# A change to a kernel

A Trainium2 kernel in raw Bass. Each change is traced through the code before it is run; then its result is given, and at the end why.

## The inputs

From the reference program:

~~~python
kernel_name = 'mk_flamingo_gated_d4_seqx_r4_b9c0dd'
~~~

The reference program's inputs, by name, type and shape:

~~~text
x: float32 [4, 1024, 256]
ctx_768: float32 [4, 77, 192]
mask_BxS2_bk0: bool [4, 77]
g_xattn: float32 [4]
g_ffn: float32 [4]
L0_xattn_ln_x_g: float32 [192]
L0_xattn_ln_x_b: float32 [192]
L0_xattn_ln_l_g: float32 [256]
L0_xattn_ln_l_b: float32 [256]
L0_xattn_qn_g: float32 [64]
L0_xattn_kn_g: float32 [64]
L0_xattn_Wq: float32 [256, 256]
L0_xattn_Wkv: float32 [512, 192]
L0_xattn_Wlkv: float32 [512, 256]
L0_xattn_Wo: float32 [256, 256]
L0_xattn_bo: float32 [256]
L0_ffn_router_w: float32 [256, 8]
L0_ffn_router_b: float32 [8]
L0_ffn_expert_w: float32 [8, 256, 256]
L0_ffn_expert_b: float32 [8, 256]
L1_xattn_Wq: float32 [256, 256]
L1_xattn_bq: float32 [256]
L1_xattn_Wk: float32 [192, 256]
L1_xattn_bk: float32 [256]
L1_xattn_Wv: float32 [192, 256]
L1_xattn_bv: float32 [256]
L1_xattn_Wo: float32 [256, 256]
L1_xattn_bo: float32 [256]
L1_ffn_gate_w: float32 [256, 8]
L1_ffn_w1: float32 [8, 256, 128]
L1_ffn_w2: float32 [8, 128, 256]
L1_ffn_w3: float32 [8, 256, 128]
L2_xattn_Wq: float32 [256, 1024]
L2_xattn_Wkv: float32 [192, 2048]
L2_xattn_Wproj: float32 [1024, 256]
L2_xattn_bproj: float32 [256]
L2_ffn_kernel: float32 [256, 256]
L2_ffn_bias: float32 [256]
L2_ffn_a: float32 [256, 16]
L2_ffn_b: float32 [16, 256]
L3_xattn_Wq: float32 [256, 256]
L3_xattn_bq: float32 [256]
L3_xattn_Wk: float32 [192, 256]
L3_xattn_bk: float32 [256]
L3_xattn_Wv: float32 [192, 256]
L3_xattn_bv: float32 [256]
L3_xattn_W1: float32 [256, 512]
L3_xattn_b1: float32 [512]
L3_xattn_W2: float32 [512, 256]
L3_xattn_b2: float32 [256]
L3_ffn_router_w: float32 [8, 256]
L3_ffn_w1: float32 [8, 256, 1024]
L3_ffn_b1: float32 [8, 1024]
L3_ffn_w2: float32 [8, 1024, 256]
L3_ffn_b2: float32 [8, 256]
~~~

## The kernel

This version passes the check below. Parts that the changes do not touch are left out, as marked.

~~~python
from contextlib import ExitStack, contextmanager
import concourse.bass as bass
from concourse import mybir
F32 = mybir.dt.float32
BF16 = mybir.dt.bfloat16
U8 = mybir.dt.uint8
U32 = mybir.dt.uint32
ALU = mybir.AluOpType
ACT = mybir.ActivationFunctionType
AX = mybir.AxisListType
P = 128
B, S, D = 4, 1024, 256
T = S // P
DK = D // P
BLK = 512
NB = S // BLK
TB = BLK // P
M = 77
C = 192
C1 = C - P
E = 8
# ... lines 22 to 34 left out
EPS = 1e-5
# ... lines 36 to 44 left out
def flamingo_kernel(nc, a, out, upto=8):
    ctx = ExitStack()
    with ctx:
        named = []
        def sb(name, shape, dt=F32, stack=ctx):
            named.append(name)
            name = name if stack is ctx else f"{name}_{len(named)}"
            return stack.enter_context(nc.sbuf_tensor(name, shape, dt))
        def sem(name):
            return ctx.enter_context(nc.semaphore(name))
        psum = ctx.enter_context(nc.psum_tensor("psum", [P, 8 * 512], F32))
        def bank(i, n=512):
            return psum[:, 512 * i:512 * i + n]
# ... lines 58 to 70 left out
                def _(sp):
                    sp.sem_clear(range(old[0].num, old[-1].num + 1))
# ... lines 73 to 76 left out
        ident = sb("ident", [P, P])
# ... lines 78 to 82 left out
        tg = sb("tg", [P, 8])
        neg_half = sb("neg_half", [P, 16])
# ... lines 85 to 95 left out
        xn = sb("xn", [P, T, D])
        xT = sb("xT", [P, DK, S])
# ... lines 98 to 110 left out
        e0_b = wsb("e0_b", [E, D])
        w1_q = wsb("w1_q", [P, DK, D])
        w1_k = wsb("w1_k", [P, 2, D])
        w1_v = wsb("w1_v", [P, 2, D])
# ... lines 115 to 124 left out
        w3_q = wsb("w3_q", [P, DK, D])
        w3_k = wsb("w3_k", [P, 2, D])
        w3_v = wsb("w3_v", [P, 2, D])
# ... lines 128 to 130 left out
        def col(name, k=0):
            return cols[:, COLS[name] + k:COLS[name] + k + 1]
        def row(name):
            return rows[:, ROWS[name] * D:(ROWS[name] + 1) * D]
# ... lines 135 to 215 left out
            def _(act):
                loaded(act, "cols")
                act.activation(tg[:, :], cols[:, COLS["gates"]:COLS["gates"] + 8], ACT.Tanh).then_inc(tanhed, 1)
# ... lines 219 to 244 left out
        def tiles_of(c):
            return range(c * TB, (c + 1) * TB)
        def tok(t):
# ... lines 248 to 308 stand in the diff
                    loaded(pe, group)
                    def turn_tile(t):
                        if t >= 2:
                            pe.wait_ge(evac, per * (t - 1))
                        for k in range(chunks):
# ... lines 314 to 321 stand in the diff
                            pe.wait_ge(updated, t - 1)
                        for k in range(chunks):
# ... lines 324 to 332 stand in the diff
                        for i in range(per):
                            n = min(4, chunks - 4 * i)
# ... lines 335 to 348 stand in the diff
                    for t in range(T):
# ... lines 350 to 364 stand in the diff
        def probs(n):
            return xn[:, 2 * (n % NPT):2 * (n % NPT) + 2, :].rearrange("p t d -> p (t d)")
        def load_stage(b):
            with stage("load", 11) as (block, (xs, cs, ms, stated, added, powed, normed, masked, turned,
# ... lines 369 to 407 left out
                def _(pool):
                    pool.wait_ge(stated, 2)
                    pool.tensor_scalar(rs[:, 0:1], mv[:, 1:2], EPS, None, ALU.add).then_inc(added, 1)
                    pool.wait_ge(added, 1)
                    pool.tensor_tensor(rs[:, 1:2], rs[:, 0:1], neg_half[0:M, 0:1], ALU.pow).then_inc(powed, 1)
                @block.tensor
                def _(pe):
                    pe.wait_ge(cs, 16)
                    pe.transpose(bank(0, M), c_tok[:, 0:P], ident[0:M, 0:M])
                    pe.transpose(bank(1, M)[0:C1, :], c_tok[:, P:C], ident[0:M, 0:M]).then_inc(turned, 1)
                    pe.wait_ge(normed, 1)
                    pe.transpose(bank(2, M), c_nrm[:, 0:P], ident[0:M, 0:M])
                    pe.transpose(bank(3, M)[0:C1, :], c_nrm[:, P:C], ident[0:M, 0:M]).then_inc(turned, 1)
                @block.scalar
                def _(act):
# ... lines 423 to 426 left out
                    act.activation(cnT[:, 0, :], bank(2, M), ACT.Identity, bias=col("ln_x_b", 0),
                                   scale=col("ln_x_g", 0)).then_inc(evac, 1)
                    act.activation(cnT[0:C1, 1, :], bank(3, M)[0:C1, :], ACT.Identity,
                                   bias=col("ln_x_b", 1)[0:C1, :], scale=col("ln_x_g", 1)[0:C1, :]).then_inc(evac, 1)
        NK0 = T + 1
        KEYS0 = S + M
# ... lines 433 to 440 stand in the diff
                fl = sb("fl", [P, NK0, 2 * H0], stack=tmp)
                ri = sb("ri", [P, NK0, 2 * H0], stack=tmp)
# ... lines 443 to 551 left out
                def _(pool):
# ... lines 553 to 555 left out
                    for j in range(NK0):
                        n = key_rows(j)
                        h = 0 if j < T else H0
                        pool.wait_ge(summed, j + 1)
                        pool.tensor_scalar(fl[0:n, j, h:], ss[0:n, j, h:], 1.0 / DH0, 1e-16, ALU.mult,
                                           ALU.max).then_inc(floored, 1)
# ... lines 562 to 567 stand in the diff
                mx = sb("mx", [P, 2, TB], stack=tmp)
# ... lines 569 to 684 left out
        def chained(dve, step):
            count = [0]
            def chain(op):
                count[0] += 1
                op.then_inc(step, 1)
                dve.wait_ge(step, count[0])
# ... lines 691 to 698 stand in the diff
                wt = sb("wt", [P, T, E], stack=tmp)
                s1 = sb("s1", [P, 5, T], stack=tmp)
                wT = sb("wT", [E, T, P], stack=tmp)
                PAIRS = E // 2
                NBK = 5
                @block.tensor
                def _(pe):
                    loaded(pe, "e0")
                    for t in range(T):
                        for k in range(DK):
# ... lines 709 to 714 stand in the diff
                            if n >= NBK:
                                pe.wait_ge(added, 2 * (n - NBK + 1))
                            for k in range(DK):
# ... lines 718 to 735 stand in the diff
                    act.activation(ex[:, :, :], lg[:, :, :], ACT.Exp).then_inc(exped, 1)
                    act.wait_ge(turned, 1)
                    act.activation(wT[:, 0:TB, :], bank(5)[0:E, :].rearrange("p (t q) -> p t q", q=P),
# ... lines 739 to 744 stand in the diff
                    total, inverse, best, order, gate = (s1[:, i, :] for i in range(5))
                    dve.wait_ge(logged, 1)
# ... lines 747 to 759 left out
                    for t in range(T):
                        for e in range(E):
                            n = t * E + e
                            dve.wait_ge(mm_done, n // 2 + 1)
                            if e:
                                dve.wait_ge(added, n)
# ... lines 766 to 778 stand in the diff
                one2 = sb("one2", [P, T, E], stack=tmp)
                wt = sb("wt", [P, T, E], stack=tmp)
# ... lines 781 to 787 left out
                def _(pe):
# ... lines 789 to 809 left out
                    def down_pair(n):
# ... lines 811 to 817 left out
                        mm.then_inc(down, 1)
                    for n in range(N + 3):
                        if n < N:
                            up(n)
                        if 2 <= n < N + 2:
# ... lines 823 to 828 stand in the diff
                    act.activation(ex[:, :, :], lg[:, :, :], ACT.Exp).then_inc(exped, 1)
                    act.wait_ge(weighted, 1)
                    def evacuate(n):
                        act.wait_ge(turned, n + 1)
# ... lines 833 to 836 left out
                    for n in range(N + 2):
                        if n < N:
                            t, p = divmod(n, PAIRS)
                            act.wait_ge(up_done, n + 1)
                            if n >= 2:
                                act.wait_ge(gated_h, n - 1)
                            for i in range(2):
                                e = 2 * p + i
                                act.activation(sl[:, n % 2, i, :], bank(n % 3)[:, i * D:i * D + P], ACT.Silu,
# ... lines 846 to 851 stand in the diff
                    total, inverse, best, order, gate = (s1[:, i, :] for i in range(5))
                    dve.wait_ge(logged, 1)
                    chain(dve.tensor_copy(lg[:, :, :], bank(7, T * E).rearrange("p (t e) -> p t e", e=E)))
                    chain(dve.tensor_reduce(total, lg[:, :, :], AX.X, ALU.max))
                    dve.tensor_tensor(lg[:, :, :], lg[:, :, :], over(total), ALU.subtract).then_inc(centred, 1)
# ... lines 857 to 865 left out
                    dve.tensor_tensor(wt[:, :, :], one1[:, :, :], over(inverse), ALU.mult).then_inc(weighted, 1)
                    dve.wait_ge(weighted, 1)
                    def update(t):
# ... lines 869 to 874 stand in the diff
                        if n >= 2:
                            dve.wait_ge(turned, n - 1)
# ... lines 877 to 882 left out
                        op.then_inc(gated_h, 1)
                        if n >= PAIRS + 2 and n % PAIRS == 2:
# ... lines 885 to 892 stand in the diff
                    loaded(pe, group)
                    for g in range(G):
                        for kc, r in enumerate((P, C1 + 1)):
# ... lines 896 to 914 left out
                def _(act):
                    for i in range(G * NB):
                        g, c = divmod(i, NB)
                        act.wait_ge(q_done, i + 1)
                        act.activation(qT[:, g, blk(c)], bank(i % 2), ACT.Identity,
                                       bias=col(bq, g)).then_inc(q_evac, 1)
# ... lines 921 to 942 left out
                def _(pool):
                    for g in range(G):
                        pool.tensor_copy(vbig[:, :, g, DH1::DH1 + 1], head_of_row[:, :, :])
                    for i in range(G * NB):
# ... lines 947 to 952 stand in the diff
                HALF = GM // 2
# ... lines 954 to 986 left out
                def _(act):
                    for c in range(NB):
                        act.wait_ge(turned, c + 1)
                        act.activation(shift[:, blk(c)], bank(6 + c)[0:H1, :], ACT.Copy,
                                       scale=-1.0).then_inc(shifted, 1)
# ... lines 992 to 1056 left out
        def clipped_attend_stage(name, qT, kbd, vbig, shift, o_tok):
            with stage(name, 7) as (block, (sdone, clipped, shifted, edone, pv, recd, ok)), ExitStack() as tmp:
# ... lines 1059 to 1108 left out
                def _(dve):
# ... lines 1110 to 1129 left out
                    for n in range(total):
# ... lines 1131 to 1138 left out
                        if n >= len(CH) + 3 and (n - 3) % len(CH) == 0:
                            normalise((n - 3) // len(CH) - 1)
                    subtract(total - 1)
# ... lines 1142 to 1148 stand in the diff
                    for j in range(KC2):
                        for kc, r in enumerate((P, C1)):
                            mm = pe.matmul(bank(j // 4)[:, (j % 4) * M:(j % 4 + 1) * M], w2_kv[0:r, kc, tok(j)],
                                           ctxT[0:r, kc, :], start=(kc == 0), stop=(kc == 1))
                    mm.then_inc(k_done, 1)
# ... lines 1154 to 1160 left out
                def _(act):
                    act.wait_ge(k_done, 1)
                    for i in range(2):
                        for p in range(2):
                            r = slice(DH2 * p, DH2 * (p + 1))
                            act.activation(kT[r, 8 * i + p:8 * i + 8:2, :],
                                           bank(i, 4 * M)[r, :].rearrange("p (j m) -> p j m", m=M),
                                           ACT.Copy).then_inc(k_evac, 1)
# ... lines 1169 to 1178 left out
                def _(pool):
                    pool.memset(v_aug[:, :, :], 1.0).then_inc(cleared, 1)
                    pool.memset(xn[:, :, :], 0.0).then_inc(cleared, 1)
                    pool.wait_ge(cleared, 2)
                    pool.wait_ge(k_evac, 4)
                    for p in range(2):
# ... lines 1185 to 1194 stand in the diff
                oT = sb("oT2", [P, 2, KC2, P], stack=tmp)
                mx = sb("mx", [P, TB, 2], stack=tmp)
# ... lines 1197 to 1201 left out
                def _(pe):
# ... lines 1203 to 1283 left out
                    for u in range(UNITS):
# ... lines 1285 to 1292 left out
                            queries(u + 2)
                        if u + 1 < UNITS:
# ... lines 1295 to 1300 stand in the diff
                        act.wait_ge(q_done, u + 1)
                        if u >= 3:
                            act.wait_ge(sdone, 2 * (u - 2))
                            act.wait_ge(q_bf, u - 2)
# ... lines 1305 to 1320 left out
                    for u in range(UNITS):
# ... lines 1322 to 1330 left out
                        if u + 2 < UNITS:
                            queries(u + 2)
# ... lines 1333 to 1338 stand in the diff
                        pool.wait_ge(q_evac, u + 1)
# ... lines 1340 to 1345 stand in the diff
                        for i in range(2):
                            dve.wait_ge(scored, 2 * u + i + 1)
                            if u:
                                dve.wait_ge(turned, u)
# ... lines 1350 to 1369 left out
                    def update(c):
                        high_half(c * TB)
                        for t in tiles_of(c):
                            if t % TB + 1 < TB:
                                high_half(t + 1)
# ... lines 1375 to 1380 stand in the diff
                            largest(u + 1)
                        if u and u % KC2 == 0:
                            update(u // KC2 - 1)
                        outputs(u, 0)
# ... lines 1385 to 1391 stand in the diff
                    loaded(pe, "lora")
                    for c in range(NB):
# ... lines 1394 to 1397 left out
                    for t in range(T):
                        if t >= 4:
                            pe.wait_ge(updated, t - 3)
                        for k in range(DK):
                            pe.matmul(bank(2 + t % 4, D), xT[:, k, tok(t)], wq8[:, k, :], start=(k == 0), stop=False)
# ... lines 1403 to 1421 stand in the diff
                @block.tensor
                def _(pe):
# ... lines 1424 to 1429 left out
                    for c in range(NB):
# ... lines 1431 to 1440 left out
                        for t in tiles_of(c):
                            if t >= 2:
                                pe.wait_ge(updated, t - 1)
                            for m in range(HC):
# ... lines 1445 to 1450 stand in the diff
                        for k in range(DK):
                            act.wait_ge(turned, DK * c + k + 1)
                            act.activation(oT[:, k, blk(c)], bank(DK * c + k), ACT.Copy).then_inc(evac, 1)
                    for c in range(NB):
                        if c:
                            act.wait_ge(summed, TB * c)
                        for m in range(HC):
                            n = c * HC + m
# ... lines 1459 to 1470 stand in the diff
                lg = sb("lg", [P, T, E], stack=tmp)
                ex = sb("ex", [P, T, E], stack=tmp)
                onehot = sb("onehot", [P, T, E], stack=tmp)
                before = sb("before", [P, T + 1, E], stack=tmp)
# ... lines 1475 to 1478 left out
                def _(sp):
                    sp.dma_start(residual.rearrange("(b t p) d -> b p t d", p=P, t=T)[bass.ds(b, 1)]
                                 .rearrange("o p t d -> p (o t) d"), x[:, :, :]).then_inc(saved, 16)
                    sp.wait_ge(saved, 16)
# ... lines 1483 to 1495 left out
                def _(act):
                    act.wait_ge(centred, 1)
                    act.activation(ex[:, :, :], lg[:, :, :], ACT.Exp).then_inc(exped, 1)
# ... lines 1499 to 1536 left out
                def _(pool):
                    pool.wait_ge(placed, 1)
                    for t in range(T):
                        pool.indirect_dma_start(out=slots_in, out_offset=bass.IndirectOffsetOnAxis(
                            ap=to[:, t:t + 1], axis=0), in_=xn[:, t, :], in_offset=None,
                            bounds_check=SLOTS - 1, oob_is_err=False).then_inc(sent, 16)
                    pool.wait_ge(sent, b * (16 * T) + 16 * T)
# ... lines 1544 to 1591 left out
                def _(act):
                    for n in range(2 * FC):
                        half, f = divmod(n, FC)
                        act.wait_ge(up_done, n + 1)
                        act.activation(hT[:, f, half * HALF:(half + 1) * HALF], bank(4 + n % 2, HALF), ACT.Gelu,
                                       bias=b1[:, f:f + 1]).then_inc(gelued, 1)
# ... lines 1598 to 1623 left out
                def _(sp):
                    sp.dma_start(x[:, :, :], residual.rearrange(of_batch, p=P, t=T)[bass.ds(b, 1)]
                                 .rearrange("o p t d -> p (o t) d")).then_inc(xs, 16)
                    sp.wait_ge(summed, T)
                    sp.dma_start(out.rearrange(of_batch, p=P, t=T)[bass.ds(b, 1)]
                                 .rearrange("o p t d -> p (o t) d"), x[:, :, :]).then_inc(stored, 16)
                    sp.wait_ge(stored, 16)
# ... lines 1631 to 1641 left out
                def _(pool):
                    pool.wait_ge(indexed, 1)
                    for t in range(T):
                        pool.indirect_dma_start(out=got[:, t, :], out_offset=None, in_=slots_out,
                                                in_offset=bass.IndirectOffsetOnAxis(ap=idx[:, t:t + 1], axis=0),
                                                bounds_check=SLOTS - 1, oob_is_err=True).then_inc(fetched[t], 16)
        def small_buffers(stack):
            return (sb("qT1", [P, G, S], stack=stack), sb("qTb1", [P, G, S], BF16, stack=stack),
                    sb("kbd", [P, G, GM], stack=stack), sb("kbdb", [P, G, GM], BF16, stack=stack),
                    sb("vbig", [P, len(CH), G, VW], stack=stack), sb("shift1", [H1, S], BF16, stack=stack))
# ... lines 1652 to 1658 stand in the diff
                qTb = sb("qTb0", [P, DK, S], BF16, stack=tmp)
                kTb = sb("kTb0", [P, DK, KEYS0 + 3], BF16, stack=tmp)
                v_aug = sb("v0", [P, NK0, H0, 2 * DH0], stack=tmp)
                qkv0_stage(qT, kT, qTb, kTb, v_aug)
# ... lines 1663 to 1683 stand in the diff
                    v_aug = sb("v2", [P, H2, DH2 + 1], stack=tmp)
# ... lines 1685 to 1702 stand in the diff
                    @block.sync
                    def _(sp):
                        sp.dma_start(out.rearrange("(b t p) d -> b p t d", p=P, t=T)[bass.ds(b, 1)]
                                     .rearrange("o p t d -> p (o t) d"), x[:, :, :]).then_inc(dumped, 16)
                        sp.wait_ge(dumped, 16)
                        for group in loads:
                            loaded(sp, group)
# ... lines 1710 to 1720 left out
                    def _(sp):
                        expert_loads(sp, 0, bufs[0], loading)
                        sp.wait_ge(loading, 16 * 5)
# ... lines 1724 to 1773 left out
~~~

## The check

Each version is built for the chip and then run in the instruction-level simulator with its race detector on. The run must end, and the outputs must be finite and agree with the reference within bounds. A version can fail by a data race, a semaphore race, a deadlock, NaN or inf, wrong values, a read of memory that it has not written, or a refusal by the build. The simulator fills memory that was never written with NaN and refuses most reads of bytes that still belong to an earlier tile.

## Change 1, to the kernel above

~~~diff
--- before.py
+++ after.py
@@ -248,61 +248,115 @@
             return slice(t * P, (t + 1) * P)
         def blk(c):
             return slice(c * BLK, (c + 1) * BLK)
-        def norm_stage(name, bias_row=None, double=False):
-            with stage(name, 10) as (block, (stated, varied, added, powed, normed, turned, evac,
-                                             biased, s2, s3)), ExitStack() as tmp:
+        NORM_SEMS = 7
+        class Norm:
+            def __init__(self, sems, stack):
+                self.stated, self.varied, self.added, self.powed, self.normed, self.turned, self.evac = sems
+                self.st = sb("st", [P, T, 6], stack=stack)
+                self.mv = sb("mv", [P, T, 2], stack=stack)
+                self.rs = sb("rs", [P, 2, T], stack=stack)
+            def vector(self, dve, t):
+                dve.bn_stats(self.st[:, t, :], x[:, t, :]).then_inc(self.stated, 1)
+                if t:
+                    self.aggregate(dve, t - 1)
+                if t == TB:
+                    self.normalise(dve, 0)
+                if t == T - 1:
+                    self.aggregate(dve, t)
+                    self.normalise(dve, 1)
+            def aggregate(self, dve, t):
+                dve.wait_ge(self.stated, t + 1)
+                dve.bn_aggr(self.mv[:, t, :], self.st[:, t, :]).then_inc(self.varied, 1)
+            def normalise(self, dve, c):
+                dve.wait_ge(self.powed, c + 1)
+                for t in tiles_of(c):
+                    dve.tensor_scalar(xn[:, t, :], x[:, t, :], self.mv[:, t, 0:1], self.rs[:, 1, t:t + 1],
+                                      ALU.subtract, ALU.mult).then_inc(self.normed, 1)
+            def gpsimd(self, pool):
+                for c in range(NB):
+                    ts = slice(c * TB, (c + 1) * TB)
+                    pool.wait_ge(self.varied, TB * (c + 1))
+                    pool.tensor_scalar(self.rs[:, 0, ts], self.mv[:, ts, 1], EPS, None, ALU.add).then_inc(self.added, 1)
+                    pool.wait_ge(self.added, c + 1)
+                    pool.tensor_tensor(self.rs[:, 1, ts], self.rs[:, 0, ts], neg_half[:, ts],
+                                       ALU.pow).then_inc(self.powed, 1)
+            def tensor(self, pe):
+                for c in range(NB):
+                    for t in tiles_of(c):
+                        pe.wait_ge(self.normed, t + 1)
+                        for k in range(DK):
+                            pe.transpose(bank(DK * c + k)[:, tok(t % TB)], xn[:, t, tok(k)],
+                                         ident[:, :]).then_inc(self.turned, 1)
+            def scalar(self, act):
+                for c in range(NB):
+                    act.wait_ge(self.turned, DK * TB * (c + 1))
+                    for k in range(DK):
+                        act.activation(xT[:, k, blk(c)], bank(DK * c + k), ACT.Copy).then_inc(self.evac, 1)
+        def add_bias(pool, name, biased):
+            for t in range(T):
+                pool.tensor_tensor(x[:, t, :], x[:, t, :], row(name), ALU.add).then_inc(biased, 1)
+        def first_norm_stage():
+            with stage("norm0", 7) as (block, (stated, varied, added, powed, normed, turned, evac)), \
+                    ExitStack() as tmp:
                 st = sb("st", [P, T, 6], stack=tmp)
                 mv = sb("mv", [P, T, 2], stack=tmp)
                 rs = sb("rs", [P, 2, T], stack=tmp)
-                rounds = 2 if double else 1
+                ROUNDS = 2 * NB
                 @block.vector
                 def _(dve):
-                    for r in range(rounds):
+                    def stats(n):
+                        r, c = divmod(n, NB)
                         src = x if r == 0 else xn
                         if r:
-                            dve.wait_ge(normed, T * r)
-                        for t in range(T):
+                            dve.wait_ge(normed, TB * (n - NB + 1))
+                        for i, t in enumerate(tiles_of(c)):
                             dve.bn_stats(st[:, t, :], src[:, t, :]).then_inc(stated, 1)
-                        for t in range(T):
-                            dve.wait_ge(stated, T * r + t + 1)
+                        for i, t in enumerate(tiles_of(c)):
+                            dve.wait_ge(stated, TB * n + i + 1)
                             dve.bn_aggr(mv[:, t, :], st[:, t, :]).then_inc(varied, 1)
-                        dve.wait_ge(powed, r + 1)
-                        for t in range(T):
+                    def normalise(n):
+                        r, c = divmod(n, NB)
+                        src = x if r == 0 else xn
+                        dve.wait_ge(powed, n + 1)
+                        for t in tiles_of(c):
                             dve.tensor_scalar(xn[:, t, :], src[:, t, :], mv[:, t, 0:1], rs[:, 1, t:t + 1],
                                               ALU.subtract, ALU.mult).then_inc(normed, 1)
+                    stats(0)
+                    stats(1)
+                    normalise(0)
+                    stats(2)
+                    normalise(1)
+                    stats(3)
+                    normalise(2)
+                    normalise(3)
                 @block.gpsimd
                 def _(pool):
-                    for r in range(rounds):
-                        pool.wait_ge(varied, T * (r + 1))
-                        pool.tensor_scalar(rs[:, 0, :], mv[:, :, 1], EPS, None, ALU.add).then_inc(added, 1)
-                        pool.wait_ge(added, r + 1)
-                        pool.tensor_tensor(rs[:, 1, :], rs[:, 0, :], neg_half[:, 0:T], ALU.pow).then_inc(powed, 1)
-                    if bias_row is not None:
-                        pool.wait_ge(normed, T)
-                        for t in range(T):
-                            pool.tensor_tensor(x[:, t, :], x[:, t, :], row(bias_row),
-                                               ALU.add).then_inc(biased, 1)
+                    for n in range(ROUNDS):
+                        c = n % NB
+                        ts = slice(c * TB, (c + 1) * TB)
+                        pool.wait_ge(varied, TB * (n + 1))
+                        pool.tensor_scalar(rs[:, 0, ts], mv[:, ts, 1], EPS, None, ALU.add).then_inc(added, 1)
+                        pool.wait_ge(added, n + 1)
+                        pool.tensor_tensor(rs[:, 1, ts], rs[:, 0, ts], neg_half[:, ts], ALU.pow).then_inc(powed, 1)
                 @block.tensor
                 def _(pe):
-                    for c in range(NB):
-                        for t in tiles_of(c):
-                            pe.wait_ge(normed, T * (rounds - 1) + t + 1)
-                            for k in range(DK):
-                                pe.transpose(bank(DK * c + k)[:, tok(t % TB)], xn[:, t, tok(k)],
-                                             ident[:, :]).then_inc(turned, 1)
+                    for t in range(T):
+                        pe.wait_ge(normed, T + t + 1)
+                        for k in range(DK):
+                            pe.transpose(bank(DK * (t // TB) + k)[:, tok(t % TB)], xn[:, t, tok(k)],
+                                         ident[:, :]).then_inc(turned, 1)
                 @block.scalar
                 def _(act):
                     for c in range(NB):
                         act.wait_ge(turned, DK * TB * (c + 1))
                         for k in range(DK):
-                            if double:
-                                act.activation(xT[:, k, blk(c)], bank(DK * c + k), ACT.Identity,
-                                               bias=col("ln_l_b", k), scale=col("ln_l_g", k)).then_inc(evac, 1)
-                            else:
-                                act.activation(xT[:, k, blk(c)], bank(DK * c + k), ACT.Copy).then_inc(evac, 1)
-        def project_stage(name, o_tok, w, group, chunks, gate, c0=0, count=T):
-            with stage(name, 4) as (block, (turned, evac, summed, updated)), ExitStack() as tmp:
+                            act.activation(xT[:, k, blk(c)], bank(DK * c + k), ACT.Identity,
+                                           bias=col("ln_l_b", k), scale=col("ln_l_g", k)).then_inc(evac, 1)
+        def project_stage(name, o_tok, w, group, chunks, gate):
+            with stage(name, 4 + NORM_SEMS) as (block, (turned, evac, summed, updated, *sems)), \
+                    ExitStack() as tmp:
                 oT = sb("oT", [P, 2, chunks, P], stack=tmp)
+                norm = Norm(sems, tmp)
                 per = (chunks + 3) // 4
                 @block.tensor
                 def _(pe):
@@ -314,8 +368,8 @@
                             pe.transpose(bank(per * (t % 2) + k // 4)[:, tok(k % 4)], o_tok[:, t, tok(k)],
                                          ident[:, :]).then_inc(turned, 1)
                     turn_tile(0)
-                    for t in range(count):
-                        if t + 1 < count:
+                    for t in range(T):
+                        if t + 1 < T:
                             turn_tile(t + 1)
                         pe.wait_ge(evac, per * (t + 1))
                         if t >= 2:
@@ -324,9 +378,10 @@
                             mm = pe.matmul(bank(6 + t % 2, D), oT[:, t % 2, k, :], w[:, k, :],
                                            start=(k == 0), stop=(k == chunks - 1))
                         mm.then_inc(summed, 1)
+                    norm.tensor(pe)
                 @block.scalar
                 def _(act):
-                    for t in range(count):
+                    for t in range(T):
                         act.wait_ge(turned, chunks * (t + 1))
                         if t >= 2:
                             act.wait_ge(summed, t - 1)
@@ -335,14 +390,21 @@
                             act.activation(oT[:, t % 2, 4 * i:4 * i + n, :],
                                            bank(per * (t % 2) + i, n * P).rearrange("p (k q) -> p k q", q=P),
                                            ACT.Copy).then_inc(evac, 1)
+                    norm.scalar(act)
                 @block.vector
                 def _(dve):
-                    for t in range(count):
+                    for t in range(T):
                         dve.wait_ge(summed, t + 1)
-                        dve.scalar_tensor_tensor(out=x[:, c0 + t, :], in0=bank(6 + t % 2, D), scalar=tg[:, gate:gate + 1],
-                                                 in1=x[:, c0 + t, :], op0=ALU.mult, op1=ALU.add).then_inc(updated, 1)
+                        dve.scalar_tensor_tensor(out=x[:, t, :], in0=bank(6 + t % 2, D), scalar=tg[:, gate:gate + 1],
+                                                 in1=x[:, t, :], op0=ALU.mult, op1=ALU.add).then_inc(updated, 1)
+                        dve.wait_ge(updated, t + 1)
+                        norm.vector(dve, t)
+                @block.gpsimd
+                def _(pool):
+                    norm.gpsimd(pool)
         def project_T_stage(name, oT, w, group, chunks, gate):
-            with stage(name, 2) as (block, (summed, updated)):
+            with stage(name, 2 + NORM_SEMS) as (block, (summed, updated, *sems)), ExitStack() as tmp:
+                norm = Norm(sems, tmp)
                 @block.tensor
                 def _(pe):
                     loaded(pe, group)
@@ -350,15 +412,24 @@
                         if t >= 4:
                             pe.wait_ge(updated, t - 3)
                         for k in range(chunks):
-                            mm = pe.matmul(bank(t % 4, D), oT[:, k, tok(t)], w[:, k, :],
+                            mm = pe.matmul(bank(4 + t % 4, D), oT[:, k, tok(t)], w[:, k, :],
                                            start=(k == 0), stop=(k == chunks - 1))
                         mm.then_inc(summed, 1)
+                    norm.tensor(pe)
+                @block.scalar
+                def _(act):
+                    norm.scalar(act)
+                @block.gpsimd
+                def _(pool):
+                    norm.gpsimd(pool)
                 @block.vector
                 def _(dve):
                     for t in range(T):
                         dve.wait_ge(summed, t + 1)
-                        dve.scalar_tensor_tensor(out=x[:, t, :], in0=bank(t % 4, D), scalar=tg[:, gate:gate + 1],
+                        dve.scalar_tensor_tensor(out=x[:, t, :], in0=bank(4 + t % 4, D), scalar=tg[:, gate:gate + 1],
                                                  in1=x[:, t, :], op0=ALU.mult, op1=ALU.add).then_inc(updated, 1)
+                        dve.wait_ge(updated, t + 1)
+                        norm.vector(dve, t)
         def halves(h):
             return (slice(64 * (h % 2), 64 * (h % 2) + 64), slice(64 - 64 * (h % 2), 128 - 64 * (h % 2)))
         NPT = 4
@@ -433,8 +504,8 @@
         def key_rows(j):
             return P if j < T else M
         def qkv0_stage(qT, kT, qTb, kTb, v_aug):
-            with stage("qkv0", 11) as (block, (qk_done, v_done, squared, summed, floored, powed, normed, turned,
-                                               evac, v_evac, cleared)), ExitStack() as tmp:
+            with stage("qkv0", 12) as (block, (qk_done, v_done, squared, summed, floored, powed, normed, turned,
+                                               evac, v_evac, cleared, biased)), ExitStack() as tmp:
                 sq = xn[:, 0:4, :].rearrange("p (i z) d -> p i (z d)", i=2)
                 qk = xn[:, 4:8, :].rearrange("p (i z) d -> p i (z d)", i=2)
                 ss = sb("ss", [P, NK0, 2 * H0], stack=tmp)
@@ -562,6 +633,7 @@
                         pool.wait_ge(floored, j + 1)
                         pool.tensor_tensor(ri[0:n, j, h:], fl[0:n, j, h:], neg_half[0:n, h:2 * H0],
                                            ALU.pow).then_inc(powed, 1)
+                    add_bias(pool, "bo0", biased)
         def attend0_stage(qT, kT, qTb, kTb, v_aug, oT):
             with stage("attend0", 9) as (block, (scored, maxed, turned, shifted, sdone, edone, pv, ok,
                                                  recd)), ExitStack() as tmp:
@@ -691,8 +763,10 @@
                 return count[0]
             return chain
         def moe0_stage():
-            with stage("moe0", 10) as (block, (logged, centred, exped, step, weighted, turned, wt_ready,
-                                               mm_done, added, bias_done)), ExitStack() as tmp:
+            with stage("moe0", 11 + NORM_SEMS) as (block, (logged, centred, exped, step, weighted, turned, wt_ready,
+                                                           mm_done, added, bias_done, updated, *sems)), \
+                    ExitStack() as tmp:
+                norm = Norm(sems, tmp)
                 lg = sb("lg", [P, T, E], stack=tmp)
                 ex = sb("ex", [P, T, E], stack=tmp)
                 onehot = sb("onehot", [P, T, E], stack=tmp)
@@ -709,6 +783,18 @@
                             mm = pe.matmul(bank(6)[:, E * t:E * (t + 1)], xT[:, k, tok(t)], r0[:, k, :],
                                            start=(k == 0), stop=(k == DK - 1))
                     mm.then_inc(logged, 1)
+                    def turn_weights():
+                        pe.wait_ge(weighted, 1)
+                        for u in range(T):
+                            mm = pe.transpose(bank(5 if u < TB else 7)[0:E, tok(u % TB)], wt[:, u, :], ident[:, :])
+                        mm.then_inc(turned, 1)
+                    def bias(t):
+                        if t == 0:
+                            pe.wait_ge(wt_ready, 2)
+                        if t >= 2:
+                            pe.wait_ge(updated, t - 1)
+                        pe.matmul(bank(5 + t % 2, D), wT[:, t, :], e0_b[:, :], start=True,
+                                  stop=True).then_inc(bias_done, 1)
                     for t in range(T):
                         for p in range(PAIRS):
                             n = t * PAIRS + p
@@ -718,18 +804,12 @@
                                 mm = pe.matmul(bank(n % NBK), xT[:, k, tok(t)], e0[:, k, 512 * p:512 * (p + 1)],
                                                start=(k == 0), stop=(k == DK - 1))
                             mm.then_inc(mm_done, 1)
-                        if t == 0:
-                            pe.wait_ge(weighted, 1)
-                            for u in range(T):
-                                mm = pe.transpose(bank(5 if u < TB else 7)[0:E, tok(u % TB)], wt[:, u, :],
-                                                  ident[:, :])
-                            mm.then_inc(turned, 1)
-                    pe.wait_ge(wt_ready, 2)
-                    for t in range(T):
-                        if t >= 2:
-                            pe.wait_ge(added, 2 * T * PAIRS + t - 1)
-                        pe.matmul(bank(5 + t % 2, D), wT[:, t, :], e0_b[:, :], start=True,
-                                  stop=True).then_inc(bias_done, 1)
+                            if n == NBK - 1:
+                                turn_weights()
+                            if t and p == 1:
+                                bias(t - 1)
+                    bias(T - 1)
+                    norm.tensor(pe)
                 @block.scalar
                 def _(act):
                     act.wait_ge(centred, 1)
@@ -739,6 +819,10 @@
                                    ACT.Copy).then_inc(wt_ready, 1)
                     act.activation(wT[:, TB:T, :], bank(7)[0:E, :].rearrange("p (t q) -> p t q", q=P),
                                    ACT.Copy).then_inc(wt_ready, 1)
+                    norm.scalar(act)
+                @block.gpsimd
+                def _(pool):
+                    norm.gpsimd(pool)
                 @block.vector
                 def _(dve):
                     chain = chained(dve, step)
@@ -766,13 +850,16 @@
                             dve.scalar_tensor_tensor(out=x[:, t, :], in0=bank(n // 2 % NBK)[:, e % 2 * D:(e % 2 + 1) * D],
                                                      scalar=wt[:, t, e:e + 1], in1=x[:, t, :],
                                                      op0=ALU.mult, op1=ALU.add).then_inc(added, 1)
-                    dve.wait_ge(added, T * E)
-                    for t in range(T):
                         dve.wait_ge(bias_done, t + 1)
-                        dve.tensor_tensor(x[:, t, :], bank(5 + t % 2, D), x[:, t, :], ALU.add).then_inc(added, 1)
+                        dve.wait_ge(added, E * (t + 1))
+                        dve.tensor_tensor(x[:, t, :], bank(5 + t % 2, D), x[:, t, :], ALU.add).then_inc(updated, 1)
+                        dve.wait_ge(updated, t + 1)
+                        norm.vector(dve, t)
         def moe1_stage():
-            with stage("moe1", 12) as (block, (logged, centred, exped, step, weighted, up_done, silued, gated_h,
-                                               turned, evac, down, updated)), ExitStack() as tmp:
+            with stage("moe1", 12 + NORM_SEMS) as (block, (logged, centred, exped, step, weighted, up_done, silued,
+                                                           gated_h, turned, evac, down, updated, *sems)), \
+                    ExitStack() as tmp:
+                norm = Norm(sems, tmp)
                 lg = sb("lg", [P, T, E], stack=tmp)
                 ex = sb("ex", [P, T, E], stack=tmp)
                 one1 = sb("one1", [P, T, E], stack=tmp)
@@ -823,6 +910,7 @@
                             turn_pair(n - 2)
                         if n >= 3:
                             down_pair(n - 3)
+                    norm.tensor(pe)
                 @block.scalar
                 def _(act):
                     act.wait_ge(centred, 1)
@@ -846,6 +934,10 @@
                                                scale=wt[:, t, e:e + 1]).then_inc(silued, 1)
                         if n >= 2:
                             evacuate(n - 2)
+                    norm.scalar(act)
+                @block.gpsimd
+                def _(pool):
+                    norm.gpsimd(pool)
                 @block.vector
                 def _(dve):
                     chain = chained(dve, step)
@@ -869,6 +961,8 @@
                         dve.wait_ge(down, PAIRS * (t + 1))
                         dve.scalar_tensor_tensor(out=x[:, t, :], in0=bank(5 + t % 2, D), scalar=tg[:, 5:6],
                                                  in1=x[:, t, :], op0=ALU.mult, op1=ALU.add).then_inc(updated, 1)
+                        dve.wait_ge(updated, t + 1)
+                        norm.vector(dve, t)
                     for n in range(N):
                         t, p = divmod(n, PAIRS)
                         dve.wait_ge(silued, 2 * (n + 1))
@@ -885,8 +979,8 @@
                             update(t - 1)
                     update(T - 1)
         VW = HG * (DH1 + 1)
-        def small_prepare_stage(name, group, wq, wk, wv, bq, qT, qTb, kbd, kbdb, vbig):
-            with stage(name, 7) as (block, (q_done, q_evac, k_done, k_evac, v_done, v_evac, ones_done)), \
+        def small_prepare_stage(name, group, bias_row, wq, wk, wv, bq, qT, qTb, kbd, kbdb, vbig):
+            with stage(name, 7) as (block, (q_done, q_evac, k_done, k_evac, v_done, v_evac, biased)), \
                     ExitStack() as tmp:
                 @block.tensor
                 def _(pe):
@@ -947,6 +1041,7 @@
                         g, c = divmod(i, NB)
                         pool.wait_ge(q_evac, i + 1)
                         pool.tensor_copy(qTb[:, g, blk(c)], qT[:, g, blk(c)])
+                    add_bias(pool, bias_row, biased)
         def small_shift_stage(name, qTb, kbdb, shift, clip):
             with stage(name, 5) as (block, (scored, maxed, capped, turned, shifted)), ExitStack() as tmp:
                 mx = sb("mx", [P, T, H1], stack=tmp)
@@ -1142,7 +1237,7 @@
                     normalise(NB * G - 1)
         KC2 = H2 * DH2 // P
         def kv2_stage(kT, kTb, v_aug):
-            with stage("kv2", 5) as (block, (k_done, k_evac, v_done, v_evac, cleared)):
+            with stage("kv2", 6) as (block, (k_done, k_evac, v_done, v_evac, cleared, biased)):
                 @block.tensor
                 def _(pe):
                     loaded(pe, "w2")
@@ -1185,10 +1280,12 @@
                         r = slice(DH2 * p, DH2 * (p + 1))
                         pool.tensor_copy(kTb[r, :, :], kT[r, p::2, :]).then_inc(cleared, 1)
                     pool.wait_ge(cleared, 4)
+                    add_bias(pool, "bproj", biased)
         def attend2_stage(kT, kTb, v_aug):
-            with stage("attend2", 17) as (block, (q_done, q_evac, q_bf, scored, maxed, turned, shifted, sdone,
-                                                  edone, pv, recd, ok, o_turned, o_low, o_high, summed,
-                                                  updated)), ExitStack() as tmp:
+            with stage("attend2", 17 + NORM_SEMS) as (block, (
+                    q_done, q_evac, q_bf, scored, maxed, turned, shifted, sdone, edone, pv, recd, ok, o_turned,
+                    o_low, o_high, summed, updated, *sems)), ExitStack() as tmp:
+                norm = Norm(sems, tmp)
                 qT = sb("qT2", [P, 3, BLK], stack=tmp)
                 qTb = sb("qTb2", [P, 3, BLK], BF16, stack=tmp)
                 o_tok = sb("o2", [P, TB, H2 * DH2], stack=tmp)
@@ -1295,6 +1392,7 @@
                             turn_max(u + 1)
                         values(u, 1)
                     project(NB - 1)
+                    norm.tensor(pe)
                 @block.scalar
                 def _(act):
                     def queries(u):
@@ -1333,6 +1431,7 @@
                         if u + 1 < UNITS:
                             shift_rows(u + 1)
                     low_half(NB - 1)
+                    norm.scalar(act)
                 @block.gpsimd
                 def _(pool):
                     for u in range(UNITS):
@@ -1340,6 +1439,7 @@
                         if u >= 3:
                             pool.wait_ge(scored, 2 * (u - 2))
                         pool.tensor_copy(qTb[:, u % 3, :], qT[:, u % 3, :]).then_inc(q_bf, 1)
+                    norm.gpsimd(pool)
                 @block.vector
                 def _(dve):
                     def largest(u):
@@ -1375,6 +1475,8 @@
                             dve.wait_ge(summed, t + 1)
                             dve.scalar_tensor_tensor(out=x[:, t, :], in0=bank(6 + t % 2, D), scalar=tg[:, 2:3],
                                                      in1=x[:, t, :], op0=ALU.mult, op1=ALU.add).then_inc(updated, 1)
+                            dve.wait_ge(updated, t + 1)
+                            norm.vector(dve, t)
                     largest(0)
                     for u in range(UNITS):
                         if u + 1 < UNITS:
@@ -1385,7 +1487,9 @@
                         outputs(u, 1)
                     update(NB - 1)
         def lora_stage():
-            with stage("lora", 4) as (block, (a_done, a_evac, summed, updated)), ExitStack() as tmp:
+            with stage("lora", 5 + NORM_SEMS) as (block, (a_done, a_evac, summed, updated, biased, *sems)), \
+                    ExitStack() as tmp:
+                norm = Norm(sems, tmp)
                 lowT = sb("lowT", [16, NB, BLK], stack=tmp)
                 @block.tensor
                 def _(pe):
@@ -1403,19 +1507,30 @@
                         pe.wait_ge(a_evac, t // TB + 1)
                         pe.matmul(bank(2 + t % 4, D), lowT[:, t // TB, tok(t % TB)], lora_b[:, :], start=False,
                                   stop=True).then_inc(summed, 1)
+                    norm.tensor(pe)
                 @block.scalar
                 def _(act):
                     for c in range(NB):
                         act.wait_ge(a_done, c + 1)
                         act.activation(lowT[:, c, :], bank(c)[0:16, :], ACT.Copy).then_inc(a_evac, 1)
+                    norm.scalar(act)
+                @block.gpsimd
+                def _(pool):
+                    add_bias(pool, "bias2", biased)
+                    norm.gpsimd(pool)
                 @block.vector
                 def _(dve):
                     for t in range(T):
                         dve.wait_ge(summed, t + 1)
+                        dve.wait_ge(biased, t + 1)
                         dve.scalar_tensor_tensor(out=x[:, t, :], in0=bank(2 + t % 4, D), scalar=tg[:, 6:7],
                                                  in1=x[:, t, :], op0=ALU.mult, op1=ALU.add).then_inc(updated, 1)
+                        dve.wait_ge(updated, t + 1)
+                        norm.vector(dve, t)
         def mlp3_stage(o_tok):
-            with stage("mlp3", 6) as (block, (turned, evac, h_done, h_evac, summed, updated)), ExitStack() as tmp:
+            with stage("mlp3", 6 + NORM_SEMS) as (block, (turned, evac, h_done, h_evac, summed, updated, *sems)), \
+                    ExitStack() as tmp:
+                norm = Norm(sems, tmp)
                 oT = sb("oT", [P, DK, S], stack=tmp)
                 hT = sb("hT", [P, 2 * DK, BLK], stack=tmp)
                 HC = 2 * DK
@@ -1445,6 +1560,7 @@
                                 mm = pe.matmul(bank(6 + t % 2, D), hT[:, m, tok(t % TB)], w3_2[:, m, :],
                                                start=(m == 0), stop=(m == HC - 1))
                             mm.then_inc(summed, 1)
+                    norm.tensor(pe)
                 @block.scalar
                 def _(act):
                     for c in range(NB):
@@ -1459,12 +1575,18 @@
                             act.wait_ge(h_done, n + 1)
                             act.activation(hT[:, m, :], bank(4 + n % 2), ACT.Relu, bias=col("b1_3", m)
                                            ).then_inc(h_evac, 1)
+                    norm.scalar(act)
+                @block.gpsimd
+                def _(pool):
+                    norm.gpsimd(pool)
                 @block.vector
                 def _(dve):
                     for t in range(T):
                         dve.wait_ge(summed, t + 1)
                         dve.scalar_tensor_tensor(out=x[:, t, :], in0=bank(6 + t % 2, D), scalar=tg[:, 3:4],
                                                  in1=x[:, t, :], op0=ALU.mult, op1=ALU.add).then_inc(updated, 1)
+                        dve.wait_ge(updated, t + 1)
+                        norm.vector(dve, t)
         def dispatch_stage(b):
             with stage("dispatch", 9) as (block, (logged, centred, exped, step, chosen, counted, kept_x, placed,
                                                    saved)), ExitStack() as tmp:
@@ -1652,7 +1774,7 @@
         with nc.Fori(0, B) as b:
             at_start = turn[0]
             load_stage(b)
-            norm_stage("norm0", bias_row="bo0", double=True)
+            first_norm_stage()
             with ExitStack() as tmp:
                 qT = sb("qT0", [P, DK, S], stack=tmp)
                 kT = sb("kT0", [P, H0, KEYS0 + 3], stack=tmp)
@@ -1663,21 +1785,17 @@
                 attend0_stage(qT, kT, qTb, kTb, v_aug, xT)
             project_T_stage("project0", xT, w0_o, "w0", DK, 0)
             if upto > 1:
-                norm_stage("norm1")
                 moe0_stage()
             if upto > 2:
-                norm_stage("norm2", bias_row="bo1")
                 with ExitStack() as tmp:
                     small = small_buffers(tmp)
-                    small_prepare_stage("prepare1", "w1", w1_q, w1_k, w1_v, "bq1", *small[:5])
+                    small_prepare_stage("prepare1", "w1", "bo1", w1_q, w1_k, w1_v, "bq1", *small[:5])
                     small_shift_stage("shift1", small[1], small[3], small[5], True)
                     clipped_attend_stage("attend1", small[0], small[2], small[4], small[5], xn)
                 project_stage("project1", xn, w1_o, "w1", DK, 1)
             if upto > 3:
-                norm_stage("norm3")
                 moe1_stage()
             if upto > 4:
-                norm_stage("norm4", bias_row="bproj")
                 with ExitStack() as tmp:
                     kT = sb("kT2", [P, H2, M], stack=tmp)
                     kTb = sb("kTb2", [P, KC2, M], BF16, stack=tmp)
@@ -1685,18 +1803,15 @@
                     kv2_stage(kT, kTb, v_aug)
                     attend2_stage(kT, kTb, v_aug)
             if upto > 5:
-                norm_stage("norm5", bias_row="bias2")
                 lora_stage()
             if upto > 6:
-                norm_stage("norm6", bias_row="b2_3")
                 with ExitStack() as tmp:
                     small = small_buffers(tmp)
-                    small_prepare_stage("prepare3", "w3", w3_q, w3_k, w3_v, "bq3", *small[:5])
+                    small_prepare_stage("prepare3", "w3", "b2_3", w3_q, w3_k, w3_v, "bq3", *small[:5])
                     small_shift_stage("shift3", small[1], small[3], small[5], False)
                     small_attend_stage("attend3", small[0], small[2], small[4], small[5], xn)
                 mlp3_stage(xn)
             if upto > 7:
-                norm_stage("norm7")
                 dispatch_stage(b)
             else:
                 with stage("dump", 1) as (block, (dumped,)):
~~~

### Trace

1. Hunks, in order.
 - `Norm` (7 semaphores; `st`, `mv`, `rs`): writes `xn`, PSUM banks 0-3 and `xT`.
 - `add_bias` on GpSimd over `x`.
 - `first_norm_stage`: the two rounds of norm0, split in halves.
 - `project_stage`: loses `c0`/`count`, gains `Norm`. Banks 0, 1, 6, 7.
 - `project_T_stage`: accumulators move from banks 0-3 to 4-7, gains `Norm`.
 - `qkv0_stage`: `add_bias` of "bo0" at the end of the GpSimd stream.
 - `moe0_stage`: weight transposes move to n = 4, bias matmuls go inside the loop, new semaphore `updated`, `Norm` at the end. Banks 0-7.
 - `moe1_stage`: `Norm`. Banks 0-2 up, 5 and 6 down.
 - `small_prepare_stage`, `kv2_stage`: `add_bias`.
 - `attend2_stage`, `lora_stage`, `mlp3_stage`: `Norm`; lora also adds "bias2" before its update.
 - Main loop: norm1 to norm7 removed.

2. `first_norm_stage`, with TB = 4, NB = 2, ROUNDS = 4. `stats(0)` raises `stated` and `varied` to 4, `stats(1)` to 8. GpSimd n = 0 waits `varied` 4 and raises `powed` to 1; `normalise(0)` waits for it and raises `normed` to 4. `stats(2)` waits `normed` >= 4*(2-2+1) = 4, reads `xn` 0..3 and overwrites `mv` 0..3. Could GpSimd still be reading the old `mv`? No: `powed` 1 was already waited for. Could GpSimd n = 2 overwrite `rs[:, 1, 0:4]` under `normalise(0)`? It waits `varied` 12, and those increments follow the wait on `normed` 4. `normalise(2)` waits `powed` 3, and PE starts tile 0 at `normed` 9. Clean.

3. `Norm.vector` in general. For t = 0..3 it makes statistics and aggregates t-1. At t = 4 it aggregates tile 3 (`varied` = 4), waits `powed` 1, and writes `xn` 0..3 (`normed` = 4). At t = 7 it aggregates 6 and 7, waits `powed` 2, and `normed` reaches 8. The reads of `x[:, t, :]` follow `dve.wait_ge(updated, t + 1)`. GpSimd waits only on `varied`, so there is no cycle.
 The consequence for every host stage: `normed` 1..4 are met while tiles 5..7 of that stage are still being accumulated. `norm.tensor` may then write banks 0 and 1 before the host stage has finished, held back only by PE's own program order. Each stage therefore needs banks 0 and 1 free at that point.

4. `project_T_stage`. Accumulators are now in `bank(4 + t % 4, D)`, read by VectorE from the same expression. The transposes use banks 0-3, so they are disjoint. `xT` is both the operand and the target of `norm.scalar`; ScalarE waits `turned` 8, incremented by transposes behind all the matmuls on PE, and the Trainium skill states that matmuls complete in program order. Closed.

5. `project_stage` with `o_tok` = `xn`. Does `normalise(0)` overwrite `xn` 0..3 before PE has read them? It follows `summed` >= 5, and the matmul of tile 4 follows the transposes of tiles 0..4. Banks 0 and 1 were evacuated: the last trip waits `evac` >= 8. Accumulators sit in 6 and 7. Closed.

6. `moe0_stage`, deadlock question. PAIRS = 4, N = 32, NBK = 5. n = 0..4 wait for nothing. At n = 4 `turn_weights` waits `weighted`, which VectorE raises before its expert loop. n = 5 waits `added` 2, then `bias(0)` waits `wt_ready` 2. In general `bias(t)` sits at n = 4t+5, behind `added` >= 8t+2 and `updated` >= t-1. VectorE reaches `added` 8t+8 before waiting `bias_done` t+1. No cycle. Bank 5 is free after `wt_ready`; bank 6 (logits) was copied before `weighted`.

7. `moe0_stage`, banks at the end. Pair n lies in `bank(n % NBK)`, that is banks 0-4:
 - pair 27 in bank 2
 - pair 28 in bank 3
 - pair 29 in bank 4
 - pair 30 in bank 0
 - pair 31 in bank 1

 PE's last pair, n = 31, waits `added` >= 2*(31-5+1) = 54, so pairs 0..26 have been read. Then `bias(T - 1)` waits `updated` >= 6, so tiles 0..5 are complete (`added` 48, already implied). Next comes `norm.tensor(pe)`: c = 0, t = 0, `pe.wait_ge(self.normed, 1)`.

 Is `normed` 1 late enough? VectorE ran `normalise(dve, 0)` at t = 4, before it touched tile 5. `updated` >= 6 therefore implies `normed` >= 4, and the waits for tiles 0..3 pass at once. The eight transposes go to `bank(DK * c + k)[:, tok(t % TB)]`, that is banks 0 and 1, columns 0..511.

 Has VectorE read pairs 30 and 31 by then? Pair 30 (tile 7, e = 4, 5) needs `added` past 60 and pair 31 past 62. PE has only been promised 54. No other wait stands between the matmul of n = 31 and the transposes: `loaded`, `turn_weights` and `bias` add none on `added`. So PE overwrites bank 0 while `in0=bank(n // 2 % NBK)[:, e % 2 * D:...]` for n = 60, 61 is unordered against it, and likewise bank 1 for n = 62, 63.

 Could `mm_done` order them? It orders the matmul before the read, not the read before the later transpose. The finding stands: an unordered PE write against VectorE PSUM reads.

8. Timing of step 7. When PE passes `added` 54, VectorE has three operations of tile 6 or so left (e = 6, 7 and the bias add), then statistics, then tile 7. PE needs two matmuls and one bias matmul before its transposes. Overwriting before the read is therefore expected in practice, and would also put transposed `xn` values into tile 7 of `x`. The same-bank meeting is also what the Trainium skill's PSUM page names a collision.

9. Remaining `Norm` hosts.
 - `moe1_stage`: banks 0-2 are consumed before `gated_h`, on which the turns depend; down sums are in 5 and 6. The turn banks are in omitted lines.
 - `lora_stage`: banks 0 and 1 hold `a_done` results, evacuated behind `a_evac`; sums use 2-5, and banks 2 and 3 are written only after `normed` 5, which follows `updated` 8.
 - `mlp3_stage`: banks 0-3 are the evacuated turns, sums in 6 and 7.
 - `attend2_stage`: `update(0)` runs mid-loop but only for t < 4, so `xn`, which `probs` uses, is not touched until `update(1)`, and that follows PE's value matmuls.

10. Bias moves. Each `add_bias` runs after the norm that read the unbiased `x` and before the next update: bo0 in qkv0, bo1 in prepare1, bproj in kv2, b2_3 in prepare3. In lora, VectorE waits `biased` t+1. The semaphore allocator is left out, so whether its sets hold 24 is not decided here.

11. Weighing. The bank 0 and 1 overlap at the end of `moe0_stage` needs no special schedule, since nothing orders the accesses. Wrong values would follow from it, but the race detector meets the unordered access first. The forecast is a data race in PSUM between the early norm transposes and the expert sums of tile 7.

Verdict before the run: it fails with a data race (chance of passing: 4 in 100).

### Result

The version failed with a data race.

~~~text
PsumBankConflict: PSUM bank conflict (core 0): DVE READ(psum) and the earlier PE WRITE(psum) both use PSUM bank 0, partitions 0-31, and nothing orders them: the earlier instruction is PE instruction #601 and engine DVE is only synchronized with PE instructions through #591.
Prior Instruction I-1994 :  PE Matmult wait:S[stage_0_15]>=4 out=[dt.float32@psum_set+384:[[4096, 128], [1, 128]]] in=[dt.float32@ident_set:[[128, 128], [1, 128]], dt.float32@xn_set+768:[[2048, 128], [1, 128]]] start_tensor_calc=True stop_tensor_calc=True is_transpose=True tile_size=(128, 128) tile_position=(0, 0)  update:S[stage_0_16]++1
Current Instruction I-2286 : DVE TensorScalarPtr wait:S[stage_0_8]>=60 out=[dt.float32@x_set+1792:[[2048, 128], [1, 256]]] in=[dt.float32@psum_set:[[4096, 128], [1, 256]], dt.float32@wt_64_set+60:[[64, 128], [1, 1]], dt.float32@x_set+1792:[[2048, 128], [1, 256]]] op0=AluOpType.mult reverse0=False op1=AluOpType.add reverse1=False apply_transpose=False is_tensor_scalar_addr=False is_scalar_tensor_tensor=True is_tensor_tensor_scan=False negate_second_output=False  update:S[stage_0_8]++1
~~~

## Trying a fix

Step 7 found this fault. PE #601, on `normed` (`stage_0_15`) >= 4, transposes `xn` tile 3 into bank 0; DVE I-2286, at `added` (`stage_0_8`) >= 60, still reads pair 30 there. `norm.tensor` in `moe0_stage` needs every expert sum read first: `added` 64.

~~~diff
--- before.py
+++ after.py
@@ -810,4 +810,5 @@
                                 bias(t - 1)
                     bias(T - 1)
+                    pe.wait_ge(added, T * E)
                     norm.tensor(pe)
                 @block.scalar
~~~

`added` reaches 64 only after pairs 30 and 31 are read, so banks 0 and 1 are free. The matmuls and `bias(T - 1)` precede the new wait on PE, and VectorE needs none of the transposes to reach 64, so no cycle arises. The printed waits of the other hosts cover their banks. The remaining risk is a fault in a later stage, such as `moe1_stage` or `attend2_stage`, whose left-out lines the first stop hid. Chance of passing: 83 in 100.

The patched version passed the check.

The run confirms that the wait ends the reported conflict and that no later fault was hidden within this check; the patched version was not run on a chip. The patch cures the fault. It gives up the transposes' overlap with tile 7's expert sums; moving `Norm.tensor` to other banks would not do by itself, since PE then knows only bank 7 of `moe0_stage` to be free, and the transposes of four tiles fill two banks. "The printed waits of the other hosts cover their banks" is false for `moe1_stage`, `attend2_stage` and `mlp3_stage`: the turn banks of the first, the score banks of the second and PE's waits on `evac` and `h_evac` in the third stand in left-out lines, so for these three the try rested on lines that are not printed.

## Why change 1 failed

The rule comes from the message and the Trainium skill's PSUM page: two engines on one bank and quadrant must be ordered.

Before the change the transposes stood in a separate `norm_stage`; the stage boundary, left out, likely protected them. A chip would be harmed: tile 7 can add overwritten sums, or the accesses collide (not run).

The trace in hindsight. Step 7 decided it. The message confirms bank 0 and that the write came before the read in the simulator; bank 1 has the same lack of order and the added wait covers it.

Step 3 is false in "GpSimd waits only on `varied`": `Norm.gpsimd` also waits `added` >= c + 1, which it raises itself, so no cycle arises. Step 6 is false for t = 7 in "In general `bias(t)` sits at n = 4t+5": `bias(T - 1)` stands after the loop, behind `added` >= 54 and not 58, as step 7 has it; there is still no cycle.

Step 6 rested on left-out lines for `weighted` and the logits copy in `moe0_stage`. Step 9 did so for the turn banks of `moe1_stage` and for PE's waits on the evacuated turns in `mlp3_stage`, and said nothing of the score banks of `attend2_stage`. The patched version settles these within the check, along with the semaphore supply left open in step 10.

To carry over. When a following stage is merged into the tail of another, check for each PSUM bank it reuses that the wait before its first write covers the other engine's last read of that bank; a wait on an early tile's progress need not.
